# A change to a kernel

A Trainium2 kernel in raw Bass. Each change is traced through the code before it is run; then its result is given, and at the end why.

## The inputs

From the reference program:

~~~python
kernel_name = 'mk_rec_standalone_d1_rec_r8_748985'
_drawn_inputs = setup_inputs
def setup_inputs(seed: int=0):
    np.random.seed(seed)
    _w = jnp.asarray
    def _rec_inputs():
        import jax
        import jax.numpy as jnp
        _rk = jax.random.key(seed)
        r_movie_id = jax.random.randint(jax.random.fold_in(_rk, 1), (2048, 1), 145, 999883, jnp.int32)
        r_target_movie_id = jax.random.randint(jax.random.fold_in(_rk, 2), (2048, 1), 238, 999973, jnp.int32)
        return (r_movie_id, r_target_movie_id)
    r_movie_id, r_target_movie_id = _rec_inputs()
    def _L0_rec_setup():
        import jax, jax.numpy as jnp
        import numpy as np
        VOCAB = 125000
        EMBED = 64
        BATCH = 1024
        NUM_SAMPLED = 1024
        NEG_INF = -1000000000.0
        def _log_uniform_expected_count(ids, num_sampled, range_max):
            idsf = ids.astype(jnp.float32)
            p = (jnp.log(idsf + 2.0) - jnp.log(idsf + 1.0)) / jnp.log(float(range_max) + 1.0)
            return -jnp.expm1(num_sampled * jnp.log1p(-p))
        key = jax.random.key(seed)
        k1, k2, k3, k4, k5, k6 = jax.random.split(key, 6)
        movie_id = jax.random.randint(k1, (BATCH, 1), 0, VOCAB, dtype=jnp.int32)
        target_movie_id = jax.random.randint(k2, (BATCH, 1), 0, VOCAB, dtype=jnp.int32)
        sampled_ids = jax.random.randint(k3, (NUM_SAMPLED,), 0, VOCAB, dtype=jnp.int32)
        front_emb = jax.random.normal(k4, (VOCAB, EMBED), dtype=jnp.float32) * 0.05
        after_emb = jax.random.normal(k5, (VOCAB, EMBED), dtype=jnp.float32) * 0.05
        after_bias = jax.random.normal(k6, (VOCAB,), dtype=jnp.float32) * 0.05
        return {'movie_id': movie_id, 'target_movie_id': target_movie_id, 'sampled_ids': sampled_ids, 'front_emb': front_emb, 'after_emb': after_emb, 'after_bias': after_bias}
    _L0_rec_all = _L0_rec_setup()
    _L0_rec_in = {k: v for k, v in _L0_rec_all.items() if k in ('sampled_ids', 'front_emb', 'after_emb', 'after_bias')}
    del _L0_rec_all
    return {'r_movie_id': r_movie_id, 'r_target_movie_id': r_target_movie_id, 'L0_rec_sampled_ids': _L0_rec_in['sampled_ids'], 'L0_rec_front_emb': _L0_rec_in['front_emb'], 'L0_rec_after_emb': _L0_rec_in['after_emb'], 'L0_rec_after_bias': _L0_rec_in['after_bias']}
def setup_inputs(seed=0):
    import zlib
    import numpy as np
    out = dict(_drawn_inputs(seed))
    spreads = {}
    factors = {'L0_rec_front_emb': 8.0, 'L0_rec_after_emb': 8.0, 'L0_rec_after_bias': 7.005}
    for name, (base, spread) in spreads.items():
        noise = np.random.default_rng([zlib.crc32(name.encode()), seed]).standard_normal(out[name].shape)
        drawn = base * np.exp(spread * noise) if base else spread * noise
        out[name] = jnp.asarray(drawn.astype(out[name].dtype))
    for name, factor in factors.items():
        out[name] = (out[name] * factor).astype(out[name].dtype)
    return out
~~~

## The kernel

This version passes the check below.

~~~python
import math
import numpy as np
import concourse.bass as bass
from concourse import mybir
from concourse.alu_op_type import AluOpType as ALU
from contextlib import ExitStack
P = 128
VOCAB = 125000
EMBED = 64
AUG = EMBED + 1
SAMPLES = 1024
BATCH = 2048
SAMPLE_TILES = SAMPLES // P
TILES = BATCH // P
NEG_INF = -1e9
SLOTS = 4
PAIR = 2
QUARTERS = 4
GROUP = 4
BANK = 512
CORR = SAMPLE_TILES + TILES
SQRT_HALF = 0.70710677
LOG_P = (0.070376836, -0.1151461, 0.116769984)
LOG_Q = (-0.12420141, 0.14249323, -0.16668057)
LOG_R = (0.20000714, -0.24999994, 0.3333333)
LN2_LOW, LN2_HIGH = -0.00021219444, 0.6933594
def log_uniform_loss(nc, ids, sample_row, front, after, out):
    f32, i32 = mybir.dt.float32, mybir.dt.int32
    ACT = mybir.ActivationFunctionType
    AX = mybir.AxisListType
    ctx = ExitStack()
    with ctx:
        def sb(name, shape, dt=f32):
            return ctx.enter_context(nc.sbuf_tensor(name, shape, dt))
        def sem(name):
            return ctx.enter_context(nc.semaphore(name))
        LAB = SAMPLE_TILES
        MOV = SAMPLE_TILES + TILES
        COLS = MOV + TILES
        id_cols = sb("id_cols", [P, COLS], i32)
        wrap = sb("wrap", [P, COLS])
        wrapped = sb("wrapped", [P, COLS])
        rows = sb("rows", [P, COLS], i32)
        label = sb("label", [P, TILES])
        neg_label = sb("neg_label", [P, TILES])
        sample_ids = sb("sample_ids", [P, SAMPLES], i32)
        ident = sb("ident", [P, P])
        big = sb("big", [P, 1])
        ln_big = sb("ln_big", [P, 1])
        w_rows = sb("w_rows", [P, SAMPLE_TILES, AUG])
        x_rows = sb("x_rows", [P, TILES, AUG])
        t_rows = sb("t_rows", [P, TILES, AUG])
        f32r = mybir.dt.float32r
        w_high = sb("w_high", [P, SAMPLE_TILES, 2, EMBED], f32r)
        w_low = sb("w_low", [P, SAMPLE_TILES, 2, EMBED], f32r)
        wT_high = sb("wT_high", [P, SAMPLES], f32r)
        wT_low = sb("wT_low", [P, SAMPLES], f32r)
        x_split = sb("x_split", [P, 2, PAIR, 2, EMBED], f32r)
        xT = sb("xT", [P, 2, PAIR * P], f32r)
        b_cols = sb("b_cols", [P, SAMPLE_TILES])
        b_split = sb("b_split", [P, SAMPLE_TILES, 2], f32r)
        b_parts = sb("b_parts", [P, SAMPLES], f32r)
        ones = sb("ones", [P, P], f32r)
        masks = sb("masks", [P, TILES, SAMPLES])
        prod = sb("prod", [P, TILES, AUG])
        x12 = sb("x12", [P, 2 * CORR])
        expo = sb("expo", [P, 2 * CORR], i32)
        mant_i = sb("mant_i", [P, 2 * CORR], i32)
        small = sb("small", [P, 2 * CORR])
        expf = sb("expf", [P, 2 * CORR])
        mk = sb("mk", [P, 2 * CORR])
        r = sb("r", [P, 2 * CORR])
        r2 = sb("r2", [P, 2 * CORR])
        r3 = sb("r3", [P, 2 * CORR])
        pa = sb("pa", [P, 2 * CORR])
        pq = sb("pq", [P, 2 * CORR])
        pr = sb("pr", [P, 2 * CORR])
        half = sb("half", [P, 2 * CORR])
        logs = sb("logs", [P, 2 * CORR])
        diff = sb("diff", [P, CORR])
        tt = sb("tt", [P, CORR])
        ser = sb("ser", [P, CORR])
        et = sb("et", [P, CORR])
        quot = sb("quot", [P, CORR])
        sel = sb("sel", [P, CORR], i32)
        neg_id = sb("neg_id", [P, CORR])
        log_count = sb("log_count", [P, CORR])
        row_max = sb("row_max", [P, 2, TILES])
        sums = sb("sums", [P, TILES])
        dots = sb("dots", [P, TILES])
        top = sb("top", [P, TILES])
        shifted = sb("shifted", [P, 2, TILES])
        weights = sb("weights", [P, 2, TILES])
        total = sb("total", [P, TILES])
        log_total = sb("log_total", [P, TILES])
        loss = sb("loss", [P, TILES])
        logits = ctx.enter_context(nc.psum_tensor("logits", [P, SLOTS, SAMPLES], f32))
        ids_in = sem("ids_in")
        row_in = sem("row_in")
        rows_ok = sem("rows_ok")
        consts_ok = sem("consts_ok")
        ident_step = sem("ident_step")
        ident_ok = sem("ident_ok")
        labels_ok = sem("labels_ok")
        w_in = [sem(f"w_in{q}") for q in range(QUARTERS)]
        x_in = [sem(f"x_in{k}") for k in range(2)]
        t_in = [sem(f"t_in{k}") for k in range(GROUP)]
        step = sem("step")
        t_ready = sem("t_ready")
        et_ok = sem("et_ok")
        quot_ok = sem("quot_ok")
        log_count_ok = sem("log_count_ok")
        w_high_ok = sem("w_high_ok")
        w_low_ok = sem("w_low_ok")
        w_turned = sem("w_turned")
        wT_high_ok = sem("wT_high_ok")
        wT_low_ok = sem("wT_low_ok")
        b_split_ok = sem("b_split_ok")
        b_turned = sem("b_turned")
        b_parts_ok = sem("b_parts_ok")
        x_high_ok = sem("x_high_ok")
        x_low_ok = sem("x_low_ok")
        x_turned = sem("x_turned")
        xT_ok = sem("xT_ok")
        logits_ok = sem("logits_ok")
        act_mask = sem("act_mask")
        act_square = sem("act_square")
        dve_mask = sem("dve_mask")
        max_ok = sem("max_ok")
        exp_ok = sem("exp_ok")
        dot_ok = sem("dot_ok")
        shifted_ok = sem("shifted_ok")
        weights_ok = sem("weights_ok")
        total_ok = sem("total_ok")
        log_ok = sem("log_ok")
        loss_ok = sem("loss_ok")
        out_ok = sem("out_ok")
        on_act = lambda t: t % 2 == 0
        act_masks = [t for t in range(TILES) if on_act(t)]
        dve_masks = [t for t in range(TILES) if not on_act(t)]
        block = ctx.enter_context(nc.Block())
        @block.sync
        def _(sp):
            sp.dma_start(id_cols[:, :], ids).then_inc(ids_in, 16)
            sp.dma_start(sample_ids[:, :], sample_row.rearrange("(a n) -> a n", a=1).to_broadcast([P, SAMPLES])).then_inc(row_in, 16)
            sp.wait_ge(loss_ok, 1)
            sp.dma_start(out.rearrange("(p t) -> p t", t=TILES), loss[:, :]).then_inc(out_ok, 16)
            sp.wait_ge(out_ok, 16)
        @block.gpsimd
        def _(pool):
            pool.memset(ident[:, :], 0.0).then_inc(ident_step, 1)
            pool.memset(x_rows[:, :, EMBED], 1.0).then_inc(consts_ok, 1)
            pool.memset(ones[:, :].bitcast(f32), 1.0).then_inc(consts_ok, 1)
            pool.memset(b_parts[:, :].bitcast(f32), 0.0).then_inc(consts_ok, 1)
            pool.wait_ge(ident_step, 1)
            pool.affine_select(out=ident[:, :], in_=ident[:, :], compare_op=ALU.not_equal, fill=1.0,
                               base=0, pattern=[[-1, P]], channel_multiplier=1).then_inc(ident_ok, 1)
            def gather(dst, table, col):
                return pool.indirect_dma_start(dst, None, table,
                                               bass.IndirectOffsetOnAxis(ap=rows[:, col:col + 1], axis=0))
            def x_pair(u):
                if u >= 2:
                    pool.wait_ge(x_in[u % 2], 32 * (u // 2))
                for t in (2 * u, 2 * u + 1):
                    gather(x_rows[:, t, 0:EMBED], front, MOV + t).then_inc(x_in[u % 2], 16)
            def true_row(t):
                g, k = divmod(t, GROUP)
                if g:
                    pool.wait_ge(t_in[k], 16 * g)
                gather(t_rows[:, t, :], after, LAB + t).then_inc(t_in[k], 16)
            pool.wait_ge(rows_ok, 1)
            x_pair(0)
            for j in range(SAMPLE_TILES):
                gather(w_rows[:, j, :], after, j).then_inc(w_in[j // 2], 16)
            x_pair(1)
            for u in range(2, TILES // 2):
                x_pair(u)
                true_row(u - 2)
            for t in range(TILES // 2 - 2, TILES):
                true_row(t)
        @block.tensor
        def _(pe):
            pe.wait_ge(ident_ok, 1)
            pe.wait_ge(consts_ok, 3)
            def turn_x(u):
                pe.wait_ge(x_low_ok, u + 1)
                if u >= 2:
                    pe.wait_ge(exp_ok, 2 * u - 3)
                for i in range(PAIR):
                    m = nc.tensor.transpose(logits[:, 2 * u % SLOTS, i * P:(i + 1) * P],
                                            x_split[:, u % 2, i].rearrange("p a d -> p (a d)").bitcast(f32), ident[:, :])
                m.then_inc(x_turned, 1)
            turn_x(0)
            for q in range(QUARTERS):
                pe.wait_ge(w_low_ok, q + 1)
                if q == 0:
                    pe.wait_ge(xT_ok, 1)
                for part, src in enumerate((w_high, w_low)):
                    for i in range(2):
                        m = nc.tensor.transpose(logits[:, q, part * BANK + i * P:part * BANK + (i + 1) * P],
                                                src[:, 2 * q + i].rearrange("p a d -> p (a d)").bitcast(f32), ident[:, :])
                m.then_inc(w_turned, 1)
            pe.wait_ge(b_split_ok, 1)
            pe.wait_ge(wT_high_ok, 2)
            pe.wait_ge(wT_low_ok, 2)
            for j in range(SAMPLE_TILES):
                m = nc.tensor.transpose(logits[0:2, 1, j * P:(j + 1) * P], b_split[:, j, :].bitcast(f32), ident[:, :])
            m.then_inc(b_turned, 1)
            def score(t):
                for h in range(2):
                    bank = slice(h * BANK, (h + 1) * BANK)
                    o = logits[:, t % SLOTS, bank]
                    x = xT[:, t // 2 % 2, t % 2 * P:(t % 2 + 1) * P]
                    nc.tensor.matmul(o, x, wT_high[:, bank], start=True, stop=False)
                    nc.tensor.matmul(o, x, wT_low[:, bank], start=False, stop=False)
                    m = nc.tensor.matmul(o, ones[:, :], b_parts[:, bank], start=False, stop=True)
                m.then_inc(logits_ok, 1)
            pe.wait_ge(wT_high_ok, QUARTERS)
            pe.wait_ge(wT_low_ok, QUARTERS)
            pe.wait_ge(b_parts_ok, 2)
            for u in range(TILES // 2):
                pe.wait_ge(xT_ok, u + 1)
                score(2 * u)
                if u + 1 < TILES // 2:
                    turn_x(u + 1)
                if u >= 2:
                    pe.wait_ge(exp_ok, 2 * u - 2)
                score(2 * u + 1)
        @block.scalar
        def _(act):
            nc.scalar.preload_act_table_set("natural_log_exp_and_others")
            made = [0]
            def square(t):
                nc.scalar.activation(masks[:, t, :], sample_ids[:, :], ACT.Square,
                                     bias=neg_label[:, t:t + 1], scale=1.0).then_inc(act_square, 1)
            def hit(t):
                made[0] += 1
                act.wait_ge(act_square, made[0])
                nc.scalar.activation(masks[:, t, :], masks[:, t, :], ACT.Exp, bias=ln_big[:, 0:1],
                                     scale=-256.0).then_inc(act_mask, 1)
            act.wait_ge(row_in, 16)
            act.wait_ge(labels_ok, 1)
            def raise_w(q):
                act.wait_ge(w_in[q], 32)
                j = slice(2 * q, 2 * q + 2)
                nc.scalar.mul(w_high[:, j], w_rows[:, j, 0:EMBED].rearrange("p j (a d) -> p j a d", a=1)
                              .to_broadcast([P, 2, 2, EMBED]), -1.0).then_inc(w_high_ok, 1)
            def copy_w(q):
                act.wait_ge(w_turned, q + 1)
                c = slice(2 * q * P, (2 * q + 2) * P)
                nc.scalar.copy(wT_high[:, c], logits[:, q, 0:2 * P]).then_inc(wT_high_ok, 1)
            def raise_x(u):
                act.wait_ge(x_in[u % 2], 32 * (u // 2 + 1))
                if u >= 2:
                    act.wait_ge(x_turned, u - 1)
                nc.scalar.copy(x_split[:, u % 2, :, 0, :], x_rows[:, 2 * u:2 * u + 2, 0:EMBED]).then_inc(x_high_ok, 1)
            def copy_x(u):
                act.wait_ge(x_turned, u + 1)
                if u >= 2:
                    act.wait_ge(logits_ok, 2 * u - 2)
                nc.scalar.copy(xT[:, u % 2, :], logits[:, 2 * u % SLOTS, 0:PAIR * P]).then_inc(xT_ok, 1)
            square(0)
            hit(0)
            raise_x(0)
            raise_w(0)
            copy_x(0)
            square(2)
            copy_w(0)
            raise_w(1)
            act.wait_ge(t_ready, 1)
            nc.scalar.activation(et[:, :], tt[:, :], ACT.Exp, scale=-1.0).then_inc(et_ok, 1)
            hit(2)
            copy_w(1)
            square(4)
            raise_w(2)
            act.wait_ge(quot_ok, 1)
            nc.scalar.activation(log_count[:, :], quot[:, :], ACT.Ln).then_inc(log_count_ok, 1)
            hit(4)
            copy_w(2)
            square(6)
            raise_w(3)
            copy_w(3)
            todo = [8, 10, 12, 14]
            act.wait_ge(b_turned, 1)
            nc.scalar.copy(b_parts[0:2, 0:BANK], logits[0:2, 1, 0:BANK]).then_inc(b_parts_ok, 1)
            hit(6)
            for t in range(TILES):
                if t % 2 == 0 and t + 2 < TILES:
                    raise_x(t // 2 + 1)
                act.wait_ge(max_ok, t + 1)
                nc.scalar.activation(logits[:, t % SLOTS, :], logits[:, t % SLOTS, :], ACT.Exp, bias=row_max[:, 0, t:t + 1],
                                     scale=-1.0, accum_out=sums[:, t:t + 1]).then_inc(exp_ok, 1)
                if t % 2 == 0 and t + 2 < TILES:
                    copy_x(t // 2 + 1)
                if todo:
                    if t % 2 == 0:
                        square(todo[0])
                    else:
                        hit(todo.pop(0))
            act.wait_ge(shifted_ok, 1)
            nc.scalar.activation(weights[:, :, :], shifted[:, :, :], ACT.Exp).then_inc(weights_ok, 1)
            act.wait_ge(total_ok, 1)
            nc.scalar.activation(log_total[:, :], total[:, :], ACT.Ln).then_inc(log_ok, 1)
        @block.vector
        def _(dve):
            done = [0]
            V = nc.vector
            def link(ins):
                done[0] += 1
                ins.then_inc(step, 1)
                dve.wait_ge(step, done[0])
            todo = list(dve_masks)
            def make_mask():
                if todo:
                    t = todo.pop(0)
                    V.scalar_tensor_tensor(masks[:, t, :], sample_ids[:, :], label[:, t:t + 1],
                                           big[:, 0:1].to_broadcast([P, SAMPLES]), ALU.is_equal,
                                           ALU.mult).then_inc(dve_mask, 1)
            def lower_w(q):
                dve.wait_ge(w_high_ok, q + 1)
                for a in range(2):
                    j = slice(2 * q, 2 * q + 2)
                    m = V.scalar_tensor_tensor(w_low[:, j, a], w_rows[:, j, 0:EMBED], -1.0, w_high[:, j, a].bitcast(f32),
                                               ALU.mult, ALU.subtract)
                m.then_inc(w_low_ok, 1)
            def copy_w(q):
                dve.wait_ge(w_turned, q + 1)
                c = slice(2 * q * P, (2 * q + 2) * P)
                V.tensor_copy(wT_low[:, c], logits[:, q, BANK:BANK + 2 * P]).then_inc(wT_low_ok, 1)
            def lower_x(u):
                dve.wait_ge(x_high_ok, u + 1)
                V.tensor_tensor(x_split[:, u % 2, :, 1, :], x_rows[:, 2 * u:2 * u + 2, 0:EMBED],
                                x_split[:, u % 2, :, 0, :].bitcast(f32), ALU.subtract).then_inc(x_low_ok, 1)
            dve.wait_ge(ids_in, 16)
            link(V.tensor_scalar(wrap[:, :], id_cols[:, :], 0.0, float(VOCAB), ALU.is_lt, ALU.mult))
            link(V.scalar_tensor_tensor(wrapped[:, :], id_cols[:, :], float(VOCAB - 1), wrap[:, :], ALU.min, ALU.add))
            V.tensor_scalar(rows[:, :], wrapped[:, :], 0.0, None, ALU.max).then_inc(rows_ok, 1)
            V.memset(big[:, :], -NEG_INF)
            V.memset(ln_big[:, :], math.log(-NEG_INF))
            V.tensor_scalar(label[:, :], id_cols[:, LAB:MOV], 1.0, None, ALU.mult)
            link(V.tensor_scalar(neg_label[:, :], id_cols[:, LAB:MOV], -1.0, None, ALU.mult))
            V.tensor_scalar(neg_id[:, :], id_cols[:, 0:CORR], 0.0, 3e38, ALU.min, ALU.mult).then_inc(labels_ok, 1)
            V.tensor_scalar(x12[:, 0:CORR], id_cols[:, 0:CORR], 1.0, None, ALU.add)
            link(V.tensor_scalar(x12[:, CORR:], id_cols[:, 0:CORR], 2.0, None, ALU.add))
            bits = x12[:, :].bitcast(i32)
            V.tensor_scalar(expo[:, :], bits, 23, None, ALU.logical_shift_right)
            link(V.tensor_scalar(mant_i[:, :], bits, 0x7fffff, 0x3f000000, ALU.bitwise_and, ALU.bitwise_or))
            m = mant_i[:, :].bitcast(f32)
            V.tensor_scalar(small[:, :], m, SQRT_HALF, None, ALU.is_lt)
            link(V.scalar_tensor_tensor(mk[:, :], m, SQRT_HALF, m, ALU.is_lt, ALU.mult))
            V.scalar_tensor_tensor(expf[:, :], expo[:, :], 126.0, small[:, :], ALU.subtract, ALU.subtract)
            link(V.scalar_tensor_tensor(r[:, :], m, 1.0, mk[:, :], ALU.subtract, ALU.add))
            V.tensor_scalar(pa[:, :], r[:, :], LOG_P[0], LOG_P[1], ALU.mult, ALU.add)
            V.tensor_scalar(pq[:, :], r[:, :], LOG_Q[0], LOG_Q[1], ALU.mult, ALU.add)
            V.tensor_scalar(pr[:, :], r[:, :], LOG_R[0], LOG_R[1], ALU.mult, ALU.add)
            link(V.tensor_tensor(r2[:, :], r[:, :], r[:, :], ALU.mult))
            V.tensor_tensor(pa[:, :], pa[:, :], r[:, :], ALU.mult)
            V.tensor_tensor(pq[:, :], pq[:, :], r[:, :], ALU.mult)
            V.tensor_tensor(pr[:, :], pr[:, :], r[:, :], ALU.mult)
            V.scalar_tensor_tensor(half[:, :], r2[:, :], -0.5, r[:, :], ALU.mult, ALU.add)
            link(V.tensor_tensor(r3[:, :], r2[:, :], r[:, :], ALU.mult))
            link(V.scalar_tensor_tensor(pa[:, :], pa[:, :], LOG_P[2], r3[:, :], ALU.add, ALU.mult))
            link(V.scalar_tensor_tensor(pa[:, :], pq[:, :], LOG_Q[2], pa[:, :], ALU.add, ALU.add))
            link(V.tensor_tensor(pa[:, :], pa[:, :], r3[:, :], ALU.mult))
            link(V.scalar_tensor_tensor(pa[:, :], pr[:, :], LOG_R[2], pa[:, :], ALU.add, ALU.add))
            link(V.tensor_tensor(pa[:, :], pa[:, :], r3[:, :], ALU.mult))
            link(V.scalar_tensor_tensor(pa[:, :], expf[:, :], LN2_LOW, pa[:, :], ALU.mult, ALU.add))
            link(V.tensor_tensor(half[:, :], half[:, :], pa[:, :], ALU.add))
            link(V.scalar_tensor_tensor(logs[:, :], expf[:, :], LN2_HIGH, half[:, :], ALU.mult, ALU.add))
            link(V.tensor_tensor(diff[:, :], logs[:, CORR:], logs[:, 0:CORR], ALU.subtract))
            lower_x(0)
            lower_w(0)
            log_range = math.log(VOCAB + 1.0)
            c = [SAMPLES / (n * log_range ** n) for n in range(1, 7)]
            link(V.tensor_scalar(tt[:, :], diff[:, :], c[5], c[4], ALU.mult, ALU.add))
            link(V.tensor_tensor(tt[:, :], tt[:, :], diff[:, :], ALU.mult))
            for n in (3, 2, 1):
                link(V.scalar_tensor_tensor(tt[:, :], tt[:, :], c[n], diff[:, :], ALU.add, ALU.mult))
            link(V.scalar_tensor_tensor(tt[:, :], tt[:, :], c[0], diff[:, :], ALU.add, ALU.mult))
            copy_w(0)
            lower_w(1)
            e = [(-1.0) ** n / math.factorial(n + 1) for n in range(8)]
            V.tensor_scalar(sel[:, :], tt[:, :], 0.5, None, ALU.is_lt).then_inc(t_ready, 1)
            link(V.tensor_scalar(ser[:, :], tt[:, :], e[7], e[6], ALU.mult, ALU.add))
            link(V.tensor_tensor(ser[:, :], ser[:, :], tt[:, :], ALU.mult))
            for n in (5, 4, 3, 2, 1, 0):
                link(V.scalar_tensor_tensor(ser[:, :], ser[:, :], e[n], tt[:, :], ALU.add, ALU.mult))
            copy_w(1)
            lower_w(2)
            dve.wait_ge(et_ok, 1)
            link(V.tensor_scalar(quot[:, :], et[:, :], -1.0, 1.0, ALU.mult, ALU.add))
            link(V.copy_predicated(quot[:, :], sel[:, :], ser[:, :]))
            V.tensor_tensor(quot[:, :], quot[:, :], neg_id[:, :], ALU.add).then_inc(quot_ok, 1)
            copy_w(2)
            dve.wait_ge(row_in, 16)
            make_mask()
            lower_w(3)
            dve.wait_ge(log_count_ok, 1)
            dve.wait_ge(w_in[3], 32)
            link(V.tensor_tensor(b_cols[:, :], log_count[:, 0:SAMPLE_TILES], w_rows[:, :, EMBED], ALU.subtract))
            link(V.tensor_copy(b_split[:, :, 0], b_cols[:, :]))
            V.tensor_tensor(b_split[:, :, 1], b_cols[:, :], b_split[:, :, 0].bitcast(f32), ALU.subtract).then_inc(b_split_ok, 1)
            copy_w(3)
            dve.wait_ge(b_turned, 1)
            V.tensor_copy(b_parts[0:2, BANK:], logits[0:2, 1, BANK:]).then_inc(b_parts_ok, 1)
            make_mask()
            make_mask()
            def top_logit(t):
                dve.wait_ge(logits_ok, t + 1)
                if on_act(t):
                    dve.wait_ge(act_mask, act_masks.index(t) + 1)
                else:
                    dve.wait_ge(dve_mask, dve_masks.index(t) + 1)
                V.tensor_tensor_reduce(out=logits[:, t % SLOTS, :], in0=logits[:, t % SLOTS, :], in1=masks[:, t, :],
                                       scale=1.0, scalar=3e38, op0=ALU.add, op1=ALU.min,
                                       accum_out=row_max[:, 0, t:t + 1]).then_inc(max_ok, 1)
            def dot(t):
                g, k = divmod(t, GROUP)
                dve.wait_ge(x_in[t // 2 % 2], 32 * (t // 4 + 1))
                dve.wait_ge(t_in[k], 16 * (g + 1))
                V.tensor_tensor_reduce(out=prod[:, t, :], in0=x_rows[:, t, :], in1=t_rows[:, t, :],
                                       scale=1.0, scalar=0.0, op0=ALU.mult, op1=ALU.add,
                                       accum_out=dots[:, t:t + 1]).then_inc(dot_ok, 1)
            dots_at = {3: 1, 5: 1, 7: 1, 9: 1, 11: 2, 12: 2, 13: 3, 14: 2, 15: 3}
            dots_done = 0
            dve.wait_ge(consts_ok, 3)
            for t in range(TILES):
                top_logit(t)
                if t % 2 == 0 and t + 2 < TILES:
                    lower_x(t // 2 + 1)
                if t % 2 == 0:
                    make_mask()
                for _ in range(dots_at.get(t, 0)):
                    dot(dots_done)
                    dots_done += 1
            dve.wait_ge(dot_ok, TILES)
            link(V.tensor_tensor(row_max[:, 1, :], log_count[:, SAMPLE_TILES:], dots[:, :], ALU.subtract))
            link(V.tensor_tensor(top[:, :], row_max[:, 0, :], row_max[:, 1, :], ALU.min))
            V.tensor_tensor(shifted[:, 0, :], top[:, :], row_max[:, 0, :], ALU.subtract)
            V.tensor_tensor(shifted[:, 1, :], top[:, :], row_max[:, 1, :], ALU.subtract).then_inc(shifted_ok, 1)
            dve.wait_ge(weights_ok, 1)
            dve.wait_ge(exp_ok, TILES)
            link(V.tensor_tensor(total[:, :], sums[:, :], weights[:, 0, :], ALU.mult))
            V.tensor_tensor(total[:, :], total[:, :], weights[:, 1, :], ALU.add).then_inc(total_ok, 1)
            dve.wait_ge(log_ok, 1)
            V.tensor_tensor(loss[:, :], log_total[:, :], shifted[:, 1, :], ALU.subtract).then_inc(loss_ok, 1)
def kernel(**inputs):
    import concourse.bacc as bacc
    from concourse.bass_utils import run_bass_kernel_spmd as run
    nc = bacc.Bacc("TRN2", target_bir_lowering=False, num_devices=1)
    got = {k: np.asarray(v) for k, v in inputs.items()}
    sampled = got["L0_rec_sampled_ids"]
    arrays = {
        "ids": np.concatenate([sampled.reshape(SAMPLE_TILES, P).T, got["r_target_movie_id"].reshape(P, TILES),
                               got["r_movie_id"].reshape(P, TILES)], axis=1),
        "sample_row": sampled,
        "front": got["L0_rec_front_emb"],
        "after": np.concatenate([got["L0_rec_after_emb"], got["L0_rec_after_bias"].reshape(VOCAB, 1)], axis=1),
    }
    arrays = {k: np.ascontiguousarray(a) for k, a in arrays.items()}
    args = [nc.dram_tensor(k, a.shape, mybir.dt.from_np(a.dtype), kind="ExternalInput").ap()
            for k, a in arrays.items()]
    out = nc.dram_tensor("out", (BATCH,), mybir.dt.float32, kind="ExternalOutput").ap()
    log_uniform_loss(nc, *args, out)
    return run(nc, [arrays], core_ids=[0]).results[0]["out"]
~~~

## The check

Each version is built for the chip and then run in the instruction-level simulator with its race detector on. The run must end, and the outputs must be finite and agree with the reference within bounds. A version can fail by a data race, a semaphore race, a deadlock, NaN or inf, wrong values, a read of memory that it has not written, or a refusal by the build. The simulator fills memory that was never written with NaN and refuses most reads of bytes that still belong to an earlier tile.

## Change 1, to the kernel above

~~~diff
--- before.py
+++ after.py
@@ -13,8 +13,9 @@
 SAMPLE_TILES = SAMPLES // P
 TILES = BATCH // P
 NEG_INF = -1e9
-SLOTS = 4
+SLOTS = 3
 PAIR = 2
+WARM_UP = 6
 QUARTERS = 4
 GROUP = 4
 BANK = 512
@@ -94,7 +95,11 @@
         total = sb("total", [P, TILES])
         log_total = sb("log_total", [P, TILES])
         loss = sb("loss", [P, TILES])
-        logits = ctx.enter_context(nc.psum_tensor("logits", [P, SLOTS, SAMPLES], f32))
+        psum = ctx.enter_context(nc.psum_tensor("psum", [P, 8, BANK], f32))
+        def logits(t):
+            return psum[:, 2 * (t % SLOTS):2 * (t % SLOTS) + 2, :].rearrange("p a n -> p (a n)")
+        def x_bank(u):
+            return 2 * SLOTS + u % 2
         ids_in = sem("ids_in")
         row_in = sem("row_in")
         rows_ok = sem("rows_ok")
@@ -172,11 +177,9 @@
             x_pair(0)
             for j in range(SAMPLE_TILES):
                 gather(w_rows[:, j, :], after, j).then_inc(w_in[j // 2], 16)
-            x_pair(1)
-            for u in range(2, TILES // 2):
+            for u in range(1, TILES // 2):
                 x_pair(u)
-                true_row(u - 2)
-            for t in range(TILES // 2 - 2, TILES):
+            for t in range(TILES):
                 true_row(t)
         @block.tensor
         def _(pe):
@@ -185,47 +188,58 @@
             def turn_x(u):
                 pe.wait_ge(x_low_ok, u + 1)
                 if u >= 2:
-                    pe.wait_ge(exp_ok, 2 * u - 3)
+                    pe.wait_ge(xT_ok, u - 1)
                 for i in range(PAIR):
-                    m = nc.tensor.transpose(logits[:, 2 * u % SLOTS, i * P:(i + 1) * P],
+                    m = nc.tensor.transpose(psum[:, x_bank(u), i * P:(i + 1) * P],
                                             x_split[:, u % 2, i].rearrange("p a d -> p (a d)").bitcast(f32), ident[:, :])
                 m.then_inc(x_turned, 1)
-            turn_x(0)
-            for q in range(QUARTERS):
+            def turn_w(q):
                 pe.wait_ge(w_low_ok, q + 1)
-                if q == 0:
-                    pe.wait_ge(xT_ok, 1)
                 for part, src in enumerate((w_high, w_low)):
                     for i in range(2):
-                        m = nc.tensor.transpose(logits[:, q, part * BANK + i * P:part * BANK + (i + 1) * P],
+                        m = nc.tensor.transpose(psum[:, 2 * q + part, i * P:(i + 1) * P],
                                                 src[:, 2 * q + i].rearrange("p a d -> p (a d)").bitcast(f32), ident[:, :])
                 m.then_inc(w_turned, 1)
-            pe.wait_ge(b_split_ok, 1)
-            pe.wait_ge(wT_high_ok, 2)
-            pe.wait_ge(wT_low_ok, 2)
-            for j in range(SAMPLE_TILES):
-                m = nc.tensor.transpose(logits[0:2, 1, j * P:(j + 1) * P], b_split[:, j, :].bitcast(f32), ident[:, :])
-            m.then_inc(b_turned, 1)
+            def turn_b(q):
+                pe.wait_ge(b_split_ok, 1 if q < 3 else 2)
+                pe.wait_ge(wT_high_ok, q + 1)
+                for i in range(2):
+                    m = nc.tensor.transpose(psum[0:2, 2 * q, (2 + i) * P:(3 + i) * P],
+                                            b_split[:, 2 * q + i, :].bitcast(f32), ident[:, :])
+                m.then_inc(b_turned, 1)
+            turn_x(0)
+            for q in range(QUARTERS - 1):
+                turn_w(q)
+            pe.wait_ge(xT_ok, 1)
+            for q in range(QUARTERS - 1):
+                turn_b(q)
+            pe.wait_ge(wT_low_ok, 1)
+            for _ in range(WARM_UP):
+                nc.tensor.matmul(psum[:, 1, :], ones[:, :], b_parts[:, 0:BANK], start=True, stop=True)
+            turn_w(3)
+            turn_b(3)
             def score(t):
+                if t >= SLOTS:
+                    pe.wait_ge(exp_ok, t - SLOTS + 1)
                 for h in range(2):
-                    bank = slice(h * BANK, (h + 1) * BANK)
-                    o = logits[:, t % SLOTS, bank]
+                    part = slice(h * BANK, (h + 1) * BANK)
+                    o = psum[:, 2 * (t % SLOTS) + h, :]
                     x = xT[:, t // 2 % 2, t % 2 * P:(t % 2 + 1) * P]
-                    nc.tensor.matmul(o, x, wT_high[:, bank], start=True, stop=False)
-                    nc.tensor.matmul(o, x, wT_low[:, bank], start=False, stop=False)
-                    m = nc.tensor.matmul(o, ones[:, :], b_parts[:, bank], start=False, stop=True)
+                    nc.tensor.matmul(o, x, wT_high[:, part], start=True, stop=False)
+                    nc.tensor.matmul(o, x, wT_low[:, part], start=False, stop=False)
+                    m = nc.tensor.matmul(o, ones[:, :], b_parts[:, part], start=False, stop=True)
                 m.then_inc(logits_ok, 1)
             pe.wait_ge(wT_high_ok, QUARTERS)
             pe.wait_ge(wT_low_ok, QUARTERS)
-            pe.wait_ge(b_parts_ok, 2)
+            pe.wait_ge(b_parts_ok, QUARTERS)
             for u in range(TILES // 2):
                 pe.wait_ge(xT_ok, u + 1)
                 score(2 * u)
-                if u + 1 < TILES // 2:
-                    turn_x(u + 1)
-                if u >= 2:
-                    pe.wait_ge(exp_ok, 2 * u - 2)
+                if u == 0:
+                    turn_x(1)
                 score(2 * u + 1)
+                if u + 2 < TILES // 2:
+                    turn_x(u + 2)
         @block.scalar
         def _(act):
             nc.scalar.preload_act_table_set("natural_log_exp_and_others")
@@ -243,60 +257,70 @@
             def raise_w(q):
                 act.wait_ge(w_in[q], 32)
                 j = slice(2 * q, 2 * q + 2)
-                nc.scalar.mul(w_high[:, j], w_rows[:, j, 0:EMBED].rearrange("p j (a d) -> p j a d", a=1)
-                              .to_broadcast([P, 2, 2, EMBED]), -1.0).then_inc(w_high_ok, 1)
+                nc.scalar.copy(w_high[:, j], w_rows[:, j, 0:EMBED].rearrange("p j (a d) -> p j a d", a=1)
+                               .to_broadcast([P, 2, 2, EMBED])).then_inc(w_high_ok, 1)
             def copy_w(q):
                 act.wait_ge(w_turned, q + 1)
                 c = slice(2 * q * P, (2 * q + 2) * P)
-                nc.scalar.copy(wT_high[:, c], logits[:, q, 0:2 * P]).then_inc(wT_high_ok, 1)
+                nc.scalar.copy(wT_high[:, c], psum[:, 2 * q, 0:2 * P]).then_inc(wT_high_ok, 1)
+            def copy_b(q):
+                act.wait_ge(b_turned, q + 1)
+                c = slice(2 * q * P, (2 * q + 2) * P)
+                nc.scalar.copy(b_parts[0:2, c], psum[0:2, 2 * q, 2 * P:4 * P]).then_inc(b_parts_ok, 1)
             def raise_x(u):
                 act.wait_ge(x_in[u % 2], 32 * (u // 2 + 1))
                 if u >= 2:
                     act.wait_ge(x_turned, u - 1)
-                nc.scalar.copy(x_split[:, u % 2, :, 0, :], x_rows[:, 2 * u:2 * u + 2, 0:EMBED]).then_inc(x_high_ok, 1)
+                nc.scalar.mul(x_split[:, u % 2, :, 0, :], x_rows[:, 2 * u:2 * u + 2, 0:EMBED], -1.0).then_inc(x_high_ok, 1)
             def copy_x(u):
                 act.wait_ge(x_turned, u + 1)
                 if u >= 2:
                     act.wait_ge(logits_ok, 2 * u - 2)
-                nc.scalar.copy(xT[:, u % 2, :], logits[:, 2 * u % SLOTS, 0:PAIR * P]).then_inc(xT_ok, 1)
+                nc.scalar.copy(xT[:, u % 2, :], psum[:, x_bank(u), 0:PAIR * P]).then_inc(xT_ok, 1)
             square(0)
             hit(0)
             raise_x(0)
+            square(2)
+            hit(2)
             raise_w(0)
             copy_x(0)
-            square(2)
-            copy_w(0)
-            raise_w(1)
+            square(4)
             act.wait_ge(t_ready, 1)
             nc.scalar.activation(et[:, :], tt[:, :], ACT.Exp, scale=-1.0).then_inc(et_ok, 1)
-            hit(2)
-            copy_w(1)
-            square(4)
-            raise_w(2)
+            raise_w(1)
             act.wait_ge(quot_ok, 1)
             nc.scalar.activation(log_count[:, :], quot[:, :], ACT.Ln).then_inc(log_count_ok, 1)
             hit(4)
+            raise_w(2)
+            copy_w(0)
+            copy_w(1)
             copy_w(2)
-            square(6)
+            act.wait_ge(consts_ok, 3)
+            copy_b(0)
+            copy_b(1)
+            copy_b(2)
             raise_w(3)
             copy_w(3)
+            copy_b(3)
+            raise_x(1)
+            square(6)
+            hit(6)
             todo = [8, 10, 12, 14]
-            act.wait_ge(b_turned, 1)
-            nc.scalar.copy(b_parts[0:2, 0:BANK], logits[0:2, 1, 0:BANK]).then_inc(b_parts_ok, 1)
-            hit(6)
-            for t in range(TILES):
-                if t % 2 == 0 and t + 2 < TILES:
-                    raise_x(t // 2 + 1)
+            def exps(t):
                 act.wait_ge(max_ok, t + 1)
-                nc.scalar.activation(logits[:, t % SLOTS, :], logits[:, t % SLOTS, :], ACT.Exp, bias=row_max[:, 0, t:t + 1],
-                                     scale=-1.0, accum_out=sums[:, t:t + 1]).then_inc(exp_ok, 1)
-                if t % 2 == 0 and t + 2 < TILES:
-                    copy_x(t // 2 + 1)
+                nc.scalar.activation(logits(t), logits(t), ACT.Exp, bias=row_max[:, 0, t:t + 1], scale=-1.0,
+                                     accum_out=sums[:, t:t + 1]).then_inc(exp_ok, 1)
+            for u in range(TILES // 2):
+                exps(2 * u)
+                if u + 1 < TILES // 2:
+                    copy_x(u + 1)
+                if u + 2 < TILES // 2:
+                    raise_x(u + 2)
                 if todo:
-                    if t % 2 == 0:
-                        square(todo[0])
-                    else:
-                        hit(todo.pop(0))
+                    square(todo[0])
+                exps(2 * u + 1)
+                if todo:
+                    hit(todo.pop(0))
             act.wait_ge(shifted_ok, 1)
             nc.scalar.activation(weights[:, :, :], shifted[:, :, :], ACT.Exp).then_inc(weights_ok, 1)
             act.wait_ge(total_ok, 1)
@@ -318,19 +342,18 @@
                                            ALU.mult).then_inc(dve_mask, 1)
             def lower_w(q):
                 dve.wait_ge(w_high_ok, q + 1)
-                for a in range(2):
-                    j = slice(2 * q, 2 * q + 2)
-                    m = V.scalar_tensor_tensor(w_low[:, j, a], w_rows[:, j, 0:EMBED], -1.0, w_high[:, j, a].bitcast(f32),
-                                               ALU.mult, ALU.subtract)
-                m.then_inc(w_low_ok, 1)
+                j = slice(2 * q, 2 * q + 2)
+                V.tensor_tensor(w_low[:, j], w_rows[:, j, 0:EMBED].rearrange("p j (a d) -> p j a d", a=1)
+                                .to_broadcast([P, 2, 2, EMBED]), w_high[:, j].bitcast(f32),
+                                ALU.subtract).then_inc(w_low_ok, 1)
             def copy_w(q):
                 dve.wait_ge(w_turned, q + 1)
                 c = slice(2 * q * P, (2 * q + 2) * P)
-                V.tensor_copy(wT_low[:, c], logits[:, q, BANK:BANK + 2 * P]).then_inc(wT_low_ok, 1)
+                V.tensor_copy(wT_low[:, c], psum[:, 2 * q + 1, 0:2 * P]).then_inc(wT_low_ok, 1)
             def lower_x(u):
                 dve.wait_ge(x_high_ok, u + 1)
-                V.tensor_tensor(x_split[:, u % 2, :, 1, :], x_rows[:, 2 * u:2 * u + 2, 0:EMBED],
-                                x_split[:, u % 2, :, 0, :].bitcast(f32), ALU.subtract).then_inc(x_low_ok, 1)
+                V.scalar_tensor_tensor(x_split[:, u % 2, :, 1, :], x_rows[:, 2 * u:2 * u + 2, 0:EMBED], -1.0,
+                                       x_split[:, u % 2, :, 0, :].bitcast(f32), ALU.mult, ALU.subtract).then_inc(x_low_ok, 1)
             dve.wait_ge(ids_in, 16)
             link(V.tensor_scalar(wrap[:, :], id_cols[:, :], 0.0, float(VOCAB), ALU.is_lt, ALU.mult))
             link(V.scalar_tensor_tensor(wrapped[:, :], id_cols[:, :], float(VOCAB - 1), wrap[:, :], ALU.min, ALU.add))
@@ -369,7 +392,6 @@
             link(V.scalar_tensor_tensor(logs[:, :], expf[:, :], LN2_HIGH, half[:, :], ALU.mult, ALU.add))
             link(V.tensor_tensor(diff[:, :], logs[:, CORR:], logs[:, 0:CORR], ALU.subtract))
             lower_x(0)
-            lower_w(0)
             log_range = math.log(VOCAB + 1.0)
             c = [SAMPLES / (n * log_range ** n) for n in range(1, 7)]
             link(V.tensor_scalar(tt[:, :], diff[:, :], c[5], c[4], ALU.mult, ALU.add))
@@ -377,33 +399,37 @@
             for n in (3, 2, 1):
                 link(V.scalar_tensor_tensor(tt[:, :], tt[:, :], c[n], diff[:, :], ALU.add, ALU.mult))
             link(V.scalar_tensor_tensor(tt[:, :], tt[:, :], c[0], diff[:, :], ALU.add, ALU.mult))
-            copy_w(0)
-            lower_w(1)
             e = [(-1.0) ** n / math.factorial(n + 1) for n in range(8)]
             V.tensor_scalar(sel[:, :], tt[:, :], 0.5, None, ALU.is_lt).then_inc(t_ready, 1)
             link(V.tensor_scalar(ser[:, :], tt[:, :], e[7], e[6], ALU.mult, ALU.add))
             link(V.tensor_tensor(ser[:, :], ser[:, :], tt[:, :], ALU.mult))
             for n in (5, 4, 3, 2, 1, 0):
                 link(V.scalar_tensor_tensor(ser[:, :], ser[:, :], e[n], tt[:, :], ALU.add, ALU.mult))
-            copy_w(1)
-            lower_w(2)
             dve.wait_ge(et_ok, 1)
             link(V.tensor_scalar(quot[:, :], et[:, :], -1.0, 1.0, ALU.mult, ALU.add))
             link(V.copy_predicated(quot[:, :], sel[:, :], ser[:, :]))
             V.tensor_tensor(quot[:, :], quot[:, :], neg_id[:, :], ALU.add).then_inc(quot_ok, 1)
+            lower_w(0)
+            lower_w(1)
+            def split_b(j0, j1):
+                j = slice(j0, j1)
+                link(V.tensor_tensor(b_cols[:, j], log_count[:, j], w_rows[:, j, EMBED], ALU.subtract))
+                link(V.tensor_copy(b_split[:, j, 0], b_cols[:, j]))
+                V.tensor_tensor(b_split[:, j, 1], b_cols[:, j], b_split[:, j, 0].bitcast(f32), ALU.subtract).then_inc(b_split_ok, 1)
+            lower_w(2)
+            dve.wait_ge(log_count_ok, 1)
+            for q in range(3):
+                dve.wait_ge(w_in[q], 32)
+            split_b(0, 6)
+            copy_w(0)
+            copy_w(1)
             copy_w(2)
+            dve.wait_ge(w_in[3], 32)
+            split_b(6, 8)
+            lower_w(3)
+            copy_w(3)
+            lower_x(1)
             dve.wait_ge(row_in, 16)
-            make_mask()
-            lower_w(3)
-            dve.wait_ge(log_count_ok, 1)
-            dve.wait_ge(w_in[3], 32)
-            link(V.tensor_tensor(b_cols[:, :], log_count[:, 0:SAMPLE_TILES], w_rows[:, :, EMBED], ALU.subtract))
-            link(V.tensor_copy(b_split[:, :, 0], b_cols[:, :]))
-            V.tensor_tensor(b_split[:, :, 1], b_cols[:, :], b_split[:, :, 0].bitcast(f32), ALU.subtract).then_inc(b_split_ok, 1)
-            copy_w(3)
-            dve.wait_ge(b_turned, 1)
-            V.tensor_copy(b_parts[0:2, BANK:], logits[0:2, 1, BANK:]).then_inc(b_parts_ok, 1)
-            make_mask()
             make_mask()
             def top_logit(t):
                 dve.wait_ge(logits_ok, t + 1)
@@ -411,7 +437,7 @@
                     dve.wait_ge(act_mask, act_masks.index(t) + 1)
                 else:
                     dve.wait_ge(dve_mask, dve_masks.index(t) + 1)
-                V.tensor_tensor_reduce(out=logits[:, t % SLOTS, :], in0=logits[:, t % SLOTS, :], in1=masks[:, t, :],
+                V.tensor_tensor_reduce(out=logits(t), in0=logits(t), in1=masks[:, t, :],
                                        scale=1.0, scalar=3e38, op0=ALU.add, op1=ALU.min,
                                        accum_out=row_max[:, 0, t:t + 1]).then_inc(max_ok, 1)
             def dot(t):
@@ -421,13 +447,13 @@
                 V.tensor_tensor_reduce(out=prod[:, t, :], in0=x_rows[:, t, :], in1=t_rows[:, t, :],
                                        scale=1.0, scalar=0.0, op0=ALU.mult, op1=ALU.add,
                                        accum_out=dots[:, t:t + 1]).then_inc(dot_ok, 1)
-            dots_at = {3: 1, 5: 1, 7: 1, 9: 1, 11: 2, 12: 2, 13: 3, 14: 2, 15: 3}
+            dots_at = {8: 1, 9: 2, 10: 2, 11: 2, 12: 2, 13: 2, 14: 2, 15: 3}
             dots_done = 0
             dve.wait_ge(consts_ok, 3)
             for t in range(TILES):
                 top_logit(t)
-                if t % 2 == 0 and t + 2 < TILES:
-                    lower_x(t // 2 + 1)
+                if t % 2 and t // 2 + 2 < TILES // 2:
+                    lower_x(t // 2 + 2)
                 if t % 2 == 0:
                     make_mask()
                 for _ in range(dots_at.get(t, 0)):
~~~

### Trace

1. The hunks in order.
 - Constants: `SLOTS` 4→3, `WARM_UP = 6`.
 - PSUM: one tensor `psum` [P, 8, 512]; `logits(t)` is banks 2(t%3) and 2(t%3)+1; `x_bank(u)` is bank 6 or 7.
 - Pool queue: all x pairs now go before all true rows.
 - Tensor queue: `turn_x` waits on `xT_ok`; `turn_w` and `turn_b` are per quarter; six warm-up matmuls go into bank 1; `score` has its own slot wait; the `b_parts_ok` target becomes 4; `turn_x` runs two ahead.
 - Scalar queue: the minus sign moves from w to x; `copy_b` is added; the prologue is reordered; the loop is regrouped.
 - Vector queue: `lower_w` is one 4-D `tensor_tensor`; `lower_x` negates; `split_b` runs for columns 0..5 and then 6..7; `copy_w` calls move; `lower_x` comes at odd t; `dots_at` is new.

2. PSUM layout. 8 × 512 × 4 bytes = 16 KiB per partition, exactly the eight banks. `logits(0..2)` covers banks 0 to 5. The merged `"p a n -> p (a n)"` view is contiguous. Each matmul writes 512 fp32 into one bank.

3. Signs. Before, w was negated; now `x_split` high is round(-x) and low is `x * -1 - high`, while w high and low are plain. The product is still -(x·w), and `b_cols` is still `log_count - bias`. `dots` reads the unnegated `x_rows`. The values agree.

4. Operands. The `lower_w` input is [P, 2, 2, 64] with a zero-step middle dimension, three free dims, and the output is contiguous. Both inputs are SBUF tensors starting at partition 0, so the different-quadrant hang does not apply. `copy_b` goes PSUM to SBUF on ScalarE, partitions 0 and 1 on both sides.

5. Pool queue. `x_pair(u)` for u = 2 waits `x_in[0]` 32, for u = 7 `x_in[1]` 96, each equal to all earlier increments of that semaphore. `true_row(15)` waits `t_in[3]` 48. Neither gather stream waits on the consumers, so nothing blocks there.

6. Does the prologue deadlock? Vector reaches `t_ready`, Scalar makes `et`, Vector makes `quot`, Scalar makes `log_count`. Vector `lower_w(0)`, `(1)`, `(2)` need `raise_w(0..2)`, and `raise_w(2)` comes before Scalar's `copy_w(0)`. `split_b(0, 6)` gives `b_split_ok` 1. The tensor queue runs `turn_w(0..2)`, then `turn_b(0..2)` with `wT_high_ok` 1, 2, 3. Scalar's `copy_b(0..2)` follow, then `raise_w(3)`; Vector's `lower_w(3)` gives `w_low_ok` 4; `turn_w(3)`, `copy_w(3)`, `turn_b(3)` and `copy_b(3)` finish. No cycle.

7. Bank sharing in the prologue. `turn_x(0)` uses bank 6 and `turn_w(3)` also bank 6; `pe.wait_ge(xT_ok, 1)` stands between. `turn_b(q)` rewrites bank 2q after `wT_high_ok` q+1, when Scalar's read of it has ended; Vector reads bank 2q+1. For q = 3, bank 6 waits for `wT_high_ok` 4. The warm-ups write bank 1, which only Vector's `copy_w(0)` reads, and `pe.wait_ge(wT_low_ok, 1)` closes that.

8. `b_split` in two parts. `pe.wait_ge(b_split_ok, 1 if q < 3 else 2)`: tiles 0..5 come from the first split, 6 and 7 from the second. Vector may write tiles 6 and 7 while the transposes read 0 to 5, but the bytes differ. `split_b(0, 6)` is preceded by `w_in[0..2]` at 32.

9. Who writes `b_parts` around the warm-ups? Reader: `nc.tensor.matmul(psum[:, 1, :], ones[:, :], b_parts[:, 0:BANK], ...)` reads all 128 partitions of columns 0..511. Writers:
 - the Pool memset, ordered by `pe.wait_ge(consts_ok, 3)`;
 - Scalar's `nc.scalar.copy(b_parts[0:2, c], ...)`: `copy_b(0)` writes columns 0..255 and `copy_b(1)` columns 256..511.
 
 `copy_b(0)` may start once `b_turned` is 1, `copy_b(1)` once it is 2. Both values are reached before the warm-ups are issued.

10. Does any wait order the two? On the tensor side, between `turn_b(2)` and the warm-ups stands only `wT_low_ok` 1, raised by Vector's `copy_w(0)`. Before it, Vector waited on `w_turned` 1, `w_high_ok` 3, `log_count_ok` and `w_in[0..2]`, among others; none follows a `copy_b`. The earlier `wT_high_ok` 3 follows Scalar's `copy_w(2)`, which precedes `copy_b(0)` in Scalar order. The first wait on `b_parts_ok` is `pe.wait_ge(b_parts_ok, QUARTERS)`, after the warm-ups. So the writes are not before the reads.

11. Are the reads before the writes? `copy_b(0)` and `copy_b(1)` wait for `b_turned` 1 and 2, incremented by transposes issued ahead of the warm-ups; the warm-ups increment nothing. Scalar's other wait, `consts_ok` 3, says nothing of them. The Trainium skill's overview page calls the engines independent processors ordered only by semaphores, and unsynced concurrent access to one memory a real hazard. Reads and writes of `b_parts[0:2, 0:512]` are therefore unordered in both directions. The warm-up result in bank 1 is dead, since `score(0)` overwrites it with `start=True`, so the values survive.

12. Main loop, x path. `turn_x(1)` writes bank 7 after `wT_low_ok` 4 has ended Vector's read. `turn_x(2)` writes bank 6; `b_parts_ok` 4 has ended `copy_b(3)`. `turn_x(u)` waits `xT_ok` u-1, meaning `copy_x(u-2)` of the same bank is done. `raise_x(2)` waits `x_turned` 1, and `raise_x(7)` `x_turned` 6. `copy_x(2)` waits `logits_ok` 2, so scores 0 and 1 have finished with xT slot 0; `copy_x(7)` waits 12.

13. Slots. `score(3)` waits `exp_ok` 1, `score(8)` 6, `score(15)` 13, each the exp of t-3 in that slot. Progress: `turn_x(2)` needs `lower_x(2)` at t = 1, which needs `raise_x(2)` after `exps(0)` and `copy_x(1)`; `turn_x(1)` already ran between scores 0 and 1. At u = 5 `turn_x(7)` needs `lower_x(7)` at t = 11, after `score(11)`. No cycle.

14. Masks and dots. Scalar's pairs run 0, 2, 4, 6, then 8 to 14 in loop trips 0 to 3, in `act_masks` order. Vector has mask 1 before the loop and mask t+3 at even t, with 15 at t = 12. `dots_at` sums to 1 + 12 + 3 = 16.

15. Weighing. Capacity, values, slots and progress close. The one fault is the warm-up read of `b_parts[0:2, 0:512]` against `copy_b(0)` and `copy_b(1)`, unordered on every schedule and met in the prologue. The forecast is that the race detector stops on this SBUF access.

Verdict before the run: it fails with a data race (chance of passing: 6 in 100).

### Result

The version failed with a data race.

~~~text
RaceCondition: Single-core race (core 0)
READ(b_parts) without proper synchronization with prior op WRITE(b_parts) which is Activation instruction #17, but this READ is only synchronized with Activation instructions through #16.
Prior Instruction I-440 : ACT TensorCopy wait:S[b_turned]>=1 out=[dt.float32r@b_parts_set:[[1024, 2], [1, 256]]] in=[dt.float32@psum_set+256:[[4096, 2], [1, 256]]]  update:S[b_parts_ok]++1
Current Instruction I-242 :  PE Matmult wait:S[wT_low_ok]>=1 out=[dt.float32@psum_set+512:[[4096, 128], [1, 512]]] in=[dt.float32r@b_parts_set:[[1024, 128], [1, 512]], dt.float32r@ones_set:[[128, 128], [1, 128]]] start_tensor_calc=True stop_tensor_calc=True tile_size=(128, 128) tile_position=(0, 0) 
~~~

## Trying a fix

Steps 9 to 11 found this. The current instruction, PE I-242, is a warm-up reading `b_parts` columns 0 to 511 after `wT_low_ok` 1. The prior one, ACT I-440 (Activation instruction #17), is `copy_b(0)`, writing columns 0 to 255. The read is synchronized only through #16.

~~~diff
--- before.py
+++ after.py
@@ -216,5 +216,5 @@
             pe.wait_ge(wT_low_ok, 1)
             for _ in range(WARM_UP):
-                nc.tensor.matmul(psum[:, 1, :], ones[:, :], b_parts[:, 0:BANK], start=True, stop=True)
+                nc.tensor.matmul(psum[:, 1, :], ones[:, :], wT_high[:, 0:BANK], start=True, stop=True)
             turn_w(3)
             turn_b(3)
~~~

The warm-ups now read `wT_high` columns 0 to 511, written by Scalar's `copy_w(0)` and `copy_w(1)`. `turn_b(2)` has already waited for `wT_high_ok` 3, and `copy_w(3)` writes other columns, after `turn_w(3)`. Shape and dtype match the old operand, the bank 1 result stays dead, and no wait or space is added. Both matmul operands are initialised. The remaining risk is a later fault in the main loop that the early stop hid; steps 12 to 14 find none. Chance of passing: 90 in 100.

The patched version passed the check.

The pass confirms that the check finds no race once the warm-ups read `wT_high`; the patched version was not run on a chip. The patch cures the fault: the racing read is gone, no wait is added, and all six warm-ups stay. It gives up only `b_parts` as their operand. Another place to mend is a wait for `b_parts_ok` 2 before the loop, which would keep that operand but hold the warm-ups for Scalar's copies.

## Why change 1 failed

The rule, from the Trainium skill's overview page, is that engines are ordered only by semaphores, so a read whose result is discarded still needs its operand's writers ordered before or after it. Before the change there were no warm-ups: the first matmul to read `b_parts` stood behind `pe.wait_ge(b_parts_ok, 2)`, and nothing wrote the tensor after that.

On a chip the output should be unharmed (not run): the racing read feeds only bank 1, which `score(0)` overwrites with `start=True`, and the write to `b_parts` does not depend on the read.

The trace in hindsight. Steps 9 to 11 decided it, naming the reader, `copy_b(0)` and the missing wait. The message names `copy_b(0)` alone; the pair with `copy_b(1)` stands on the code. Step 9 is false in "Both values are reached before the warm-ups are issued": `b_turned` rises when the transposes complete, and no wait holds the warm-ups for it; only their program order is fixed. The conclusion does not need it. The pass of the patched version settles, for the simulator, the doubts on the 4-D `lower_w`, banks, slots and progress, none of which the patch alters.

To carry over. When dummy warm-up matmuls are added, check that their input bytes are finished by a wait already met on that queue, and that no later writer on another engine is left unordered with the read, even if the result is discarded.
